# A change to a kernel

A Trainium2 kernel in raw Bass. Each change is traced through the code before it is run; then its result is given, and at the end why.

## The inputs

The reference program's inputs, by name, type and shape:

~~~text
x: float32 [3327, 256]
adj: int32 [3327, 3327]
L0_gnn_W_w: float32 [256, 256]
L0_gnn_W_b: float32 [256]
L0_gnn_a: float32 [64, 1]
L0_ffn_Wq: float32 [1024, 256]
L0_ffn_bq: float32 [1024]
L0_ffn_ln_g: float32 [128]
L0_ffn_ln_b: float32 [128]
L0_ffn_keys0: float32 [128, 64]
L0_ffn_keys1: float32 [128, 64]
L0_ffn_expert_down: float32 [16384, 256]
L0_ffn_expert_up: float32 [16384, 256]
~~~

## The kernel

This version passes the check below. Parts that the changes do not touch are left out, as marked.

~~~python
import concourse.bass as bass
from concourse import mybir
from contextlib import ExitStack
FP32 = mybir.dt.float32
FP16 = mybir.dt.float16
BF16 = mybir.dt.bfloat16
FP8 = mybir.dt.float8e4
U8 = mybir.dt.uint8
U16 = mybir.dt.uint16
U32 = mybir.dt.uint32
ALU = mybir.AluOpType
ACT = mybir.ActivationFunctionType
AX = mybir.AxisListType
P = 128
N = 3327
T = (N + P - 1) // P
NP = T * P
LAST = N - (T - 1) * P
D = 256
KC = D // P
H = 8
HD = D // H
HA = HD + 1
XC = 4 * HA
HT = T // 2
HN = HT * P
PASSES = 2 * H
RSCALE = 64.0
# ... lines 29 to 34 left out
def chain(eng, sem, per=0, turn=0):
    n = [0]
    def link(ins, wait=True):
        n[0] += 1
        ins.then_inc(sem, 1)
        if wait:
            if per:
                hold(eng, sem, turn * per + n[0])
            else:
                eng.wait_ge(sem, n[0])
        return ins
    link.n = n
    return link
def hold(eng, sem, value):
    eng.wait_ge(sem, value)
# ... lines 50 to 52 left out
        last = nc.tensor.matmul(o, lhs[a], rhs[b], start=start and n == 0, stop=stop and n == 2)
# ... lines 54 to 56 left out
def project(nc, x, adj, w, wb, a, identity, scratch_u, scratch_x, keep):
    with ExitStack() as ctx:
        sb = lambda n, s, d=FP32: ctx.enter_context(nc.sbuf_tensor(n, s, d))
        pb = lambda n, s, d=FP32: ctx.enter_context(nc.psum_tensor(n, s, d))
        sem = lambda n: ctx.enter_context(nc.semaphore(n))
        PARTS = 4
        cut = [HT * n // PARTS * 2 for n in range(PARTS)] + [T]
        W = D + 2 * H
        xs = sb("p_xs", [P, T, D])
        ident = sb("p_ident", [P, P])
        wn = sb("p_wn", [P, KC, D])
# ... lines 68 to 77 left out
        xh = [sb(f"p_xh{n}", [P, D]) for n in range(2)]
        xhT = [[sb(f"p_xhT{s}{n}", [P, KC, P], FP16) for n in range(2)] for s in range(2)]
        haug = sb("p_haug", [P, T, H, HA])
# ... lines 81 to 85 left out
        tv = sb("p_tv", [P, T, H])
        t1 = sb("p_t1", [P, T, H])
        bexp = sb("p_bexp", [P, T, H])
        dexp = sb("p_dexp", [P, T, H])
# ... lines 90 to 96 stand in the diff
        ps_b = pb("p_psb", [P, 512])
        ps_s = pb("p_pss", [P, 512])
        z_done, in_w, in_x = sem("p_zeroed"), sem("p_in_w"), [sem(f"p_inx{n}") for n in range(PARTS)]
        wt_done, waug_done, st_done = sem("p_wt"), sem("p_waug"), sem("p_stats")
        dv, std_done = sem("p_dv"), sem("p_std")
        xh_done, xt_done, high, low = sem("p_xh"), sem("p_xt"), sem("p_high"), sem("p_low")
        mm_done, out_done = sem("p_mm"), sem("p_out")
        dm_done, m_bc = sem("p_dm"), sem("p_mbc")
        arg_done, exp_done, scaled, u_st, x_st = sem("p_arg"), sem("p_exp"), sem("p_scaled"), sem("p_ust"), [sem("p_xst0"), sem("p_xst1")]
        pad_done, hs_done, nv_done = sem("p_pad"), sem("p_hs"), sem("p_nv")
        prod_b, prod_d, xb_high, xb_low = sem("p_prodb"), sem("p_prodd"), sem("p_xbh"), sem("p_xbl")
        with nc.Block() as block:
            @block.sync
            def _(sp):
                for n in range(PARTS):
                    if n == PARTS - 1:
                        sp.wait_ge(z_done, 1)
                        sp.dma_start(xs[:, cut[n]:T - 1, :], x[cut[n] * P:(T - 1) * P, :].rearrange("(t p) d -> p t d", p=P)).then_inc(in_x[n], 16)
                        sp.dma_start(xs[0:LAST, T - 1, :], x[(T - 1) * P:N, :]).then_inc(in_x[n], 16)
                    else:
                        sp.dma_start(xs[:, cut[n]:cut[n + 1], :], x[cut[n] * P:cut[n + 1] * P, :].rearrange("(t p) d -> p t d", p=P)).then_inc(in_x[n], 16)
                sp.wait_ge(out_done, T + 2)
# ... lines 119 to 129 stand in the diff
                v.memset(xs[:, T - 1, :], 0.0).then_inc(z_done, 1)
                v.memset(ablk[:], 0.0).then_inc(z_done, 1)
                v.memset(ones[:], 1.0).then_inc(z_done, 1)
                v.memset(ones16[:], 1.0).then_inc(z_done, 1)
                v.memset(haug[:, :, :, HD], 1.0).then_inc(z_done, 1)
                for n in range(PARTS):
                    dve.wait_ge(in_x[n], 32 if n == PARTS - 1 else 16)
                    with dve.Fori(cut[n], cut[n + 1]) as t:
                        v.bn_stats(st[:, bass.ds(t, 1), :].rearrange("p a c -> p (a c)"),
                                   xs[:, bass.ds(t, 1), :].rearrange("p a d -> p (a d)")).then_inc(st_done, 1)
# ... lines 140 to 145 left out
                for k in range(KC):
                    dve.wait_ge(wt_done, k + 1)
                    link(v.tensor_scalar(waug[0][:, k, :], ps_w[k][:, 0:W], RSCALE, None, ALU.mult))
                    v.scalar_tensor_tensor(waug[1][:, k, :], ps_w[k][:, 0:W], RSCALE, waug[0][:, k, :],
                                           ALU.mult, ALU.subtract).then_inc(waug_done, 1)
# ... lines 151 to 153 left out
                v.scalar_tensor_tensor(bias[1][:], brow[:], RSCALE, bias[0][:], ALU.mult, ALU.subtract).then_inc(waug_done, 1)
                dve.wait_ge(std_done, 1)
                link(v.reciprocal(rstd[:], rstd[:]))
                def normal(t, s):
                    dve.wait_ge(xt_done, t + 1)
                    v.tensor_scalar(xh[s][:], xs[:, bass.ds(t, 1), :].rearrange("p a d -> p (a d)"),
                                    mv[:, bass.ds(t, 1), 0], rstd[:, bass.ds(t, 1)],
                                    ALU.subtract, ALU.mult).then_inc(xh_done, 1)
                def lows(t, s):
                    dve.wait_ge(high, t + 1)
                    v.tensor_tensor(xhT[s][1][:], ps_t[s][:, 0:D].rearrange("p (c n) -> p c n", c=KC), xhT[s][0][:],
                                    ALU.subtract).then_inc(low, 1)
# ... lines 166 to 175 left out
                v.tensor_scalar(dmx[:], ident[0:2 * H, 0:2 * H], mx[:, 0:1], None, ALU.mult).then_inc(dm_done, 1)
# ... lines 177 to 179 left out
                link(v.tensor_tensor(bexp[:], uv[:, :, H:2 * H], mb, ALU.subtract), wait=False)
# ... lines 181 to 188 left out
                def product(h):
                    if h >= 2:
                        dve.wait_ge(xb_low, 2 * (h - 1))
                    v.tensor_tensor(prod[h % 2][0], haug[:, :, h, :], bc(bexp[:, :, h], HA), ALU.mult).then_inc(prod_b, 1)
                product(0)
                for h in range(H):
                    if h + 1 < H:
# ... lines 196 to 204 stand in the diff
            @block.gpsimd
            def _(pool):
                g = nc.gpsimd
                for s in range(2):
                    g.memset(keep.stage[s][:, N:NP], 0.0).then_inc(pad_done, 1)
                pool.wait_ge(pad_done, 2)
                for n in range(PARTS):
                    pool.wait_ge(in_x[n], 32 if n == PARTS - 1 else 16)
# ... lines 213 to 215 left out
                for h in range(H):
                    if h >= 2:
                        pool.wait_ge(xb_low, 2 * (h - 1))
                    g.tensor_tensor(prod[h % 2][1], haug[:, :, h, :], bc(dexp[:, :, h], HA), ALU.mult).then_inc(prod_d, 1)
            @block.scalar
            def _(act):
                s_ = nc.scalar
                s_.dma_start(wn[:], w.rearrange("(c p) d -> p c d", p=P)).then_inc(in_w, 16)
                s_.dma_start(ident[:], identity).then_inc(in_w, 16)
                s_.dma_start(brow[0:1, 0:D], wb.unsqueeze(0)).then_inc(in_w, 16)
# ... lines 226 to 234 left out
                def highs(t, s):
                    act.wait_ge(xt_done, t + 3)
                    act.wait_ge(mm_done, t + 1)
                    s_.activation(xhT[s][0][:], ps_t[s][:, 0:D].rearrange("p (c n) -> p c n", c=KC), ACT.Copy).then_inc(high, 1)
                def outs(t, s):
# ... lines 240 to 243 left out
                    s_.activation(uvT[:, bass.ds(t * P, P)], ps_w[s][0:2 * H, 0:P], ACT.Copy, scale=1.0 / RSCALE).then_inc(out_done, 1)
                highs(0, 0)
                with act.Fori(0, HT - 1) as i:
# ... lines 247 to 253 left out
                s_.activation(dexp[:], bexp[:], ACT.Exp, scale=0.2).then_inc(exp_done, 1)
                act.wait_ge(exp_done, 1)
                s_.activation(bexp[:], bexp[:], ACT.Exp).then_inc(exp_done, 1)
                act.wait_ge(arg_done, 3)
                s_.activation(keep.a[:].rearrange("p h t -> p t h"), t1[:], ACT.Exp)
# ... lines 259 to 270 stand in the diff
                pe.wait_ge(in_w, 16 * (4 + 2 * H))
                pe.wait_ge(z_done, 5)
                for k in range(KC):
                    for c in range(KC):
                        t_.transpose(ps_w[k][:, c * P:(c + 1) * P], wn[:, c, k * P:(k + 1) * P], ident[:])
                    for c in range(KC):
                        last = t_.matmul(ps_w[k][:, D:W], wn[:, c, k * P:(k + 1) * P], ablk[:, c, :],
                                         start=c == 0, stop=c == KC - 1)
                    last.then_inc(wt_done, 1)
                for c in range(KC):
                    last = t_.matmul(ps_b[0:1, 0:2 * H], bcol[:, c:c + 1], ablk[:, c, :], start=c == 0, stop=c == KC - 1)
                last.then_inc(wt_done, 1)
                pe.wait_ge(waug_done, KC + 1)
# ... lines 284 to 312 left out
                t_.matmul(ps_s[:, 0:2 * H], ones[0:2 * H, :], dmx[:], start=True, stop=True).then_inc(m_bc, 1)
                pe.wait_ge(out_done, T + 2)
                pe.wait_ge(arg_done, 1)
                for t in range(T):
                    rows = LAST if t == T - 1 else P
# ... lines 318 to 320 left out
def adjacency(nc, adj, identity, keep):
    with ExitStack() as ctx:
        sb = lambda n, s, d=FP32: ctx.enter_context(nc.sbuf_tensor(n, s, d))
        pb = lambda n, s, d=FP32: ctx.enter_context(nc.psum_tensor(n, s, d))
        sem = lambda n: ctx.enter_context(nc.semaphore(n))
        ident32 = sb("a_id32", [P, P])
        ident = sb("a_ident", [P, P], BF16)
        xd, stage = keep.xd, keep.stage
# ... lines 329 to 335 left out
        in_id, id_done, in_adj = sem("a_inid"), sem("a_id"), keep.in_adj
        tr, tr_out, copied, mm, raw_done, add_done, stage_free = (sem("a_tr"), sem("a_trout"), sem("a_copied"), sem("a_mm"),
                                                                sem("a_raw"), sem("a_add"), sem("a_sfree"))
        with nc.Block() as block:
            @block.sync
            def _(sp):
                sp.dma_start(ident32[:], identity).then_inc(in_id, 16)
            @block.gpsimd
            def _(pool):
                g = nc.gpsimd
                def load(t, s, rows=P):
                    g.dma_start(stage[s][0:rows, 0:N], adj[bass.ds(t * P, rows), :]).then_inc(in_adj[s], 16)
# ... lines 348 to 365 left out
            def _(dve):
                v = nc.vector
                dve.wait_ge(in_id, 16)
                v.tensor_copy(ident[:], ident32[:]).then_inc(id_done, 1)
                v.nop().then_inc(copied, 2)
                with dve.Fori(0, HT) as i:
                    for s in range(2):
                        t = 2 * i + s
                        dve.wait_ge(copied, t + 1)
                        dve.wait_ge(mm, t + 1)
# ... lines 376 to 380 left out
            def _(act):
                s_ = nc.scalar
                act.nop().then_inc(add_done, 2)
                with act.Fori(0, HT) as i:
                    for s in range(2):
                        t = 2 * i + s
                        act.wait_ge(mm, t + 3)
# ... lines 388 to 393 left out
            def _(pe):
                t_ = nc.tensor
                pe.nop().then_inc(mm, 2)
                pe.wait_ge(id_done, 1)
                def transposes(t, s, loads):
                    pe.wait_ge(in_adj[s], 16 * loads)
                    for n, (g0, w) in enumerate(groups):
                        if not (isinstance(t, int) and t == 0):
                            pe.wait_ge(tr_out, NG * (t - 1) + n + 1)
                        for k in range(w):
                            last = t_.transpose(ps_t[n][:, k * P:(k + 1) * P], stage[s][:, (g0 + k) * P:(g0 + k + 1) * P], ident[:])
                        last.then_inc(tr, 1)
                def products(t, s):
                    hold(pe, tr_out, NG * (t + 1))
# ... lines 408 to 414 stand in the diff
                with pe.Fori(0, HT - 1) as i:
                    transposes(2 * i + 1, 1, i + 1)
                    pe.wait_ge(add_done, 2 * i + 1)
# ... lines 418 to 426 left out
def attention(nc, scratch_u, scratch_x, keep):
    with ExitStack() as ctx:
        sb = lambda n, s, d=FP32: ctx.enter_context(nc.sbuf_tensor(n, s, d))
        pb = lambda n, s, d=FP32: ctx.enter_context(nc.psum_tensor(n, s, d))
        sem = lambda n: ctx.enter_context(nc.semaphore(n))
        PER = 3
# ... lines 433 to 440 stand in the diff
        raw = rest[:, 0:HT * XC].rearrange("p (t c) -> p t c", c=XC)
        comb = rest[:, HT * XC:HT * XC + 2 * HT * HA].rearrange("p (t k a) -> p t k a", k=2, a=HA)
        acc = pb("g_acc", [P, NB, 512])
        loaded = [sem("g_in0"), sem("g_in1")]
        signs, made, ready, free, evac, summed, pl = (sem("g_signs"), sem("g_made"), sem("g_ready"), sem("g_free"), sem("g_evac"),
                                                      sem("g_summed"), sem("g_pl"))
# ... lines 447 to 450 left out
        before = [max(m for m in range(-2 * T, n) if buf[m % (2 * T)] is buf[n]) for n in range(2 * T)]
        assert min(before) >= -CREDIT
        with nc.Block() as block:
            @block.sync
# ... lines 455 to 461 stand in the diff
                    load(p, h, s)
                for s in range(2):
                    load(s, s, s)
                with sp.Fori(1, H // 2) as q:
                    for s in range(2):
                        turn(2 * q + s, 2 * q + s, s)
                with sp.Fori(0, H // 2) as q:
# ... lines 469 to 471 left out
            def _(act):
                s_ = nc.scalar
                full = (NB - 1) * PER
                def masks(r, s, columns):
                    for j in columns:
                        n = s * T + j
                        if j == 0:
                            act.wait_ge(loaded[s], 48 * (r + 1))
                        if by_act[n]:
                            hold(act, free, 2 * T * r + before[n] + 1 + CREDIT)
                            s_.activation(buf[n][:], ub[s], ACT.Sign, bias=nv[s][:, j:j + 1], scale=-1.0, saturate=False).then_inc(signs, 1)
                def copy_out(p):
                    act.wait_ge(free, CREDIT + T * (p + 1))
                    act.wait_ge(summed, p + 1)
                    s_.activation(raw[:, 0:full, :].rearrange("p (b t) c -> p b (t c)", t=PER),
                                  acc[:, 0:NB - 1, 0:PER * XC], ACT.Copy).then_inc(evac, 1)
                    s_.activation(raw[:, full:HT, :].rearrange("p t c -> p (t c)"),
                                  acc[:, NB - 1, 0:(HT - full) * XC], ACT.Copy).then_inc(evac, 1)
# ... lines 490 to 502 left out
            def _(dve):
                v = nc.vector
                A2, D2 = 2 * (T - BY_DVE), 2 * BY_DVE
                with dve.Fori(0, 2) as half:
                    with dve.Fori(0, H // 2) as q:
# ... lines 508 to 511 left out
                        for n in range(2 * T):
                            s, j = n // T, n % T
                            if j == 0:
                                dve.wait_ge(loaded[s], 16 * 3 * (H // 2) * half + 48 * q + 48)
# ... lines 516 to 525 left out
            def _(pe):
                t_ = nc.tensor
                pe.nop().then_inc(free, CREDIT)
                pe.nop().then_inc(evac, 2)
                with pe.Fori(0, PASSES // 2) as r:
                    for n in range(2 * T):
                        s, j = n // T, n % T
                        if j == 0:
                            pe.wait_ge(loaded[s], 48 * (r + 1))
                            pe.wait_ge(evac, 2 * (2 * r + s) + 2)
                        hold(pe, ready, 2 * T * r + n + 1)
# ... lines 537 to 543 stand in the diff
                g = nc.gpsimd
                g.nop().then_inc(summed, 1)
                with pool.Fori(0, 2) as half:
                    with pool.Fori(0, H) as h:
                        p = H * half + h
                        rr = raw.rearrange("p t (k a d) -> p t k a d", k=2, a=2)
                        at = keep.adjd[:, bass.ds(half * HT, HT), bass.ds(h, 1), :].rearrange("p t a d -> p t (a d)")
# ... lines 551 to 555 left out
                        link(g.tensor_tensor(comb[:, :, 1], at, comb[:, :, 1], ALU.subtract))
                        ah = keep.a[:, bass.ds(h, 1), bass.ds(half * HT, HT)].rearrange("p a t -> p (a t)")
                        ch = keep.c[:, bass.ds(h, 1), bass.ds(half * HT, HT)].rearrange("p a t -> p (a t)")
                        link(g.tensor_tensor(comb[:, :, 0], comb[:, :, 0], bc(ah, HA), ALU.mult), wait=False)
                        link(g.tensor_tensor(comb[:, :, 1], comb[:, :, 1], bc(ch, HA), ALU.mult))
                        link(g.tensor_tensor(at, comb[:, :, 0], comb[:, :, 1], ALU.add))
def residual(nc, ctx, x, identity, keep, scratch_x1, yT, weights):
    sb = lambda n, s, d=FP32: ctx.enter_context(nc.sbuf_tensor(n, s, d))
    pb = lambda n, s, d=FP32: ctx.enter_context(nc.psum_tensor(n, s, d))
    sem = lambda n: ctx.enter_context(nc.semaphore(n))
    B = 2
    NB = T // B
    PARTS = 4
    cut = [NB * n // PARTS * B for n in range(PARTS)] + [T]
    ident = sb("r_ident", [P, P])
    xs = sb("r_xs", [P, T, D])
    flag = sb("r_flag", [P, T, H])
# ... lines 573 to 579 stand in the diff
    SL = 4
    y = [sb(f"r_y{s}", [P, D]) for s in range(SL)]
    ps = weights.banks[0:SL]
    in_id, zeroed, stored = sem("r_inid"), sem("r_z"), sem("r_stored")
    in_x = [sem(f"r_inx{n}") for n in range(PARTS)]
    fl, num, div, added, neg, ex, x1_done, stats, scales, std, y_done, tr, high, low = (
        sem("r_fl"), sem("r_num"), sem("r_div"), sem("r_added"), sem("r_neg"), sem("r_ex"), sem("r_x1"), sem("r_stats"), sem("r_scales"),
        sem("r_std"), sem("r_y"), sem("r_tr"), sem("r_high"), sem("r_low"))
    with nc.Block() as block:
        @block.sync
        def _(sp):
            for n in range(PARTS):
                if n == PARTS - 1:
                    sp.wait_ge(zeroed, 1)
                    sp.dma_start(xs[:, cut[n]:T - 1, :], x[cut[n] * P:(T - 1) * P, :].rearrange("(t p) d -> p t d", p=P)).then_inc(in_x[n], 16)
                    sp.dma_start(xs[0:LAST, T - 1, :], x[(T - 1) * P:N, :]).then_inc(in_x[n], 16)
                else:
                    sp.dma_start(xs[:, cut[n]:cut[n + 1], :], x[cut[n] * P:cut[n + 1] * P, :].rearrange("(t p) d -> p t d", p=P)).then_inc(in_x[n], 16)
            sp.dma_start(ident[:], identity).then_inc(in_id, 16)
            for n in range(PARTS):
                sp.wait_ge(x1_done, cut[n + 1] // B)
                sp.dma_start(scratch_x1[cut[n] * P:cut[n + 1] * P, :].rearrange("(t p) d -> p t d", p=P), xs[:, cut[n]:cut[n + 1], :]).then_inc(stored, 16)
            sp.wait_ge(stored, 16 * PARTS)
            sp.wait_ge(weights.loaded, weights.loads_count)
        @block.gpsimd
        def _(pool):
# ... lines 606 to 609 left out
            with pool.Fori(0, NB) as b:
                row = keep.adjd[:, bass.ds(B * b, B)]
                g.tensor_tensor(fall[:], hsum, bc(flag[:, bass.ds(B * b, B), :], HA), ALU.mult).then_inc(fl, 1)
# ... lines 613 to 616 left out
        def _(dve):
            v = nc.vector
            v.memset(xs[:, T - 1, :], 0.0).then_inc(zeroed, 1)
            def quotient(b):
# ... lines 621 to 629 left out
                v.tensor_scalar(ng[:, at, :].rearrange("p b d -> p (b d)"), h, 0.0, None, ALU.min).then_inc(neg, 1)
            def add(b):
                at = bass.ds(B * b, B)
                xt, h, e = (t[:, at, :].rearrange("p b d -> p (b d)") for t in (xs, hv, ng))
# ... lines 634 to 637 left out
            def moments(b):
                hold(dve, x1_done, b + 1)
                for n in range(B):
                    v.bn_stats(st[:, bass.ds(B * b + n, 1), :].rearrange("p a c -> p (a c)"),
# ... lines 642 to 656 stand in the diff
            last.then_inc(stats, 1)
            dve.wait_ge(stats, T + 1)
            v.tensor_scalar(rstd[:], mv[:, :, 1], EPS, None, ALU.add).then_inc(scales, 1)
            dve.wait_ge(std, 1)
            v.reciprocal(rstd[:], rstd[:]).then_inc(scales, 1)
            dve.wait_ge(scales, 2)
            def normal(t, s):
                dve.wait_ge(tr, t + 1)
                v.tensor_scalar(y[s][:], xs[:, bass.ds(t, 1), :].rearrange("p a d -> p (a d)"), mv[:, bass.ds(t, 1), 0],
                                rstd[:, bass.ds(t, 1)], ALU.subtract, ALU.mult).then_inc(y_done, 1)
            def lows(t, s):
                hold(dve, high, t + 1)
                v.tensor_tensor(yT[1][:, :, bass.ds(t * P, P)], ps[s][:, 0:D].rearrange("p (c n) -> p c n", c=KC),
                                yT[0][:, :, bass.ds(t * P, P)], ALU.subtract).then_inc(low, 1)
            for t in range(2):
                normal(t, t)
            with dve.Fori(0, (T - 2) // SL) as i:
                for s in range(SL):
                    normal(SL * i + s + 2, (s + 2) % SL)
                    lows(SL * i + s, s)
            for t in range(T - 2, T):
                lows(t, t % SL)
        @block.scalar
# ... lines 680 to 693 stand in the diff
                act.wait_ge(tr, t + SL + 1)
                s_.activation(yT[0][:, :, bass.ds(t * P, P)], ps[s][:, 0:D].rearrange("p (c n) -> p c n", c=KC), ACT.Copy).then_inc(high, 1)
            with act.Fori(0, T // SL) as i:
                for s in range(SL):
# ... lines 698 to 701 left out
        def _(pe):
            t_ = nc.tensor
            weights.tensor(pe)
# ... lines 705 to 735 left out
EA, EB = 32, 8
QUAD = 4
# ... lines 738 to 752 left out
def router_weights(nc, ctx, wq, bq, ln_g, ln_b, keys, down, identity, centre, own, k):
    sb = lambda n, s, d=FP32: ctx.enter_context(nc.sbuf_tensor(n, s, d))
    pb = lambda n, s, d=FP32: ctx.enter_context(nc.psum_tensor(n, s, d))
    sem = lambda n: ctx.enter_context(nc.semaphore(n))
    wn = sb("w_wn", [P, H, D])
    bt = sb("w_bt", [P, H])
    cm = sb("w_cm", [P, P])
# ... lines 760 to 770 left out
    rqf = sb("w_rqf", [P, 2])
    kbh = sb("w_kbh", [3 * H, H, 2 * KEYS], FP16)
    kbl = sb("w_kbl", [3 * H, H, 2 * KEYS], FP16)
# ... lines 774 to 780 stand in the diff
        for n in range(2):
            dma.dma_start(kn[:, n, :], keys[n]).then_inc(got_keys, 16)
        dma.dma_start(gb[:, 0:1], ln_g.unsqueeze(1), allow_slow_non_contiguous=True).then_inc(got_keys, 16)
        dma.dma_start(gb[:, 1:2], ln_b.unsqueeze(1), allow_slow_non_contiguous=True).then_inc(got_keys, 16)
        dma.dma_start(wn[:], wq.rearrange("(h q) d -> q h d", q=QD)).then_inc(got, 16)
        dma.dma_start(bt[:], bq.rearrange("(h q) -> q h", q=QD), allow_slow_non_contiguous=True).then_inc(got, 16)
        dma.dma_start(cm[:], centre).then_inc(got, 16)
        dma.dma_start(dn[:], down[0:EA * EB, :].rearrange("(c p) d -> p c d", p=P)).then_inc(got, 16)
        dma.dma_start(k.own[:], own).then_inc(got, 16)
    link = chain(nc.vector, st)
    def keys_first(dve):
# ... lines 792 to 803 left out
        dve.wait_ge(got_keys, 16 * 5)
        link(v.tensor_copy(k.ident16[:], k.ident[:]), wait=False)
# ... lines 806 to 820 left out
        link(v.tensor_tensor(k.rq[:, 1, :], rqf[:], k.rq[:, 0, :], ALU.subtract), wait=False)
        link(v.tensor_scalar(k.rsq[:, 1:3], half[:], gb[:, 0:1], gb[:, 0:1], ALU.mult, ALU.mult), wait=False)
        link(v.tensor_scalar(tmp[:], tmp[:], gb[:, 1:2], None, ALU.mult))
    def keys_second(dve):
        v = nc.vector
        dve.wait_ge(mm, 2)
        link(v.tensor_copy(kt[:], ps[4][:, 0:2 * KEYS]))
        link(v.tensor_scalar(kgf[:], kt[:], gb[:, 0:1], None, ALU.mult))
        link(v.tensor_copy(k.kg[:, 0, :], kgf[:]))
        link(v.tensor_tensor(k.kg[:, 1, :], kgf[:], k.kg[:, 0, :], ALU.subtract))
        dve.wait_ge(mm, 3)
        v.tensor_copy(k.bsq[:], ps[5][:, 0:2]).then_inc(ev, 1)
    def shifts(dve):
        v = nc.vector
        dve.wait_ge(mm, 4)
        for n in range(4):
            two = lambda t: t[:, 2 * n:2 * n + 2, :].rearrange("p h k -> p (h k)")
            link(v.tensor_copy(two(kbh), ps[n][0:3 * H, :]))
            v.tensor_tensor(two(kbl), ps[n][0:3 * H, :], two(kbh), ALU.subtract).then_inc(ev, 1)
# ... lines 840 to 890 stand in the diff
    with ExitStack() as ctx:
        sb = lambda n, s, d=FP32: ctx.enter_context(nc.sbuf_tensor(n, s, d))
        pb = lambda n, s, d=FP32: ctx.enter_context(nc.psum_tensor(n, s, d))
        sem = lambda n: ctx.enter_context(nc.semaphore(n))
        qT = sb("f_qT", [P, H, GT])
        qq = sb("f_qq", [P, H, GT])
        qh = sb("f_qh", [P, H, GT], FP16)
        ql = sb("f_ql", [P, H, GT], FP16)
        stdx = sb("f_stdx", [P, G, 3 * H], FP16)
        stdT = sb("f_stdT", [3 * H, GT], FP16)
# ... lines 901 to 940 left out
        S_ = {n: sem("f_" + n) for n in (
# ... lines 942 to 944 left out
        in_up = sem("f_inup")
        in_x1, in_mg = [sem("f_inx0"), sem("f_inx1")], sem("f_inmg")
        put = [sem("f_put0"), sem("f_put1")]
        def grp(name, per, g, n):
            return g * per + n
        with nc.Block() as block:
            @block.sync
            def _(sp):
                sp.dma_start(mg[:], merge).then_inc(in_mg, 16)
                for q in range(QUAD):
                    sp.dma_start(k.up[q:P:QUAD], up[0:EA * EB, :].rearrange("(a b) o -> a b o", b=EB)).then_inc(in_up, 16)
                for t in range(G):
                    sp.nop().then_inc(put[t], 16)
                def turn(g, rows):
                    for t in range(G):
                        sp.wait_ge(put[t], 16 * g + 16)
                        sp.dma_start(x1[:, t, :], scratch_x1[bass.ds((g * G + t) * P, P), :]).then_inc(in_x1[t], 16)
# ... lines 962 to 971 left out
            def _(pe):
                t_ = nc.tensor
                def queries(g):
# ... lines 975 to 1011 left out
                def transposes(g):
                    pe.wait_ge(S_["masked"], 2 * (g + 1))
                    pe.wait_ge(S_["resd"], G * g + G)
                    for t in range(G):
                        for b in range(BLK):
                            n = t * BLK + b
                            src = wm[:, t * H + 2 * b:t * H + 2 * b + 2, :].rearrange("p h c -> p (h c)")
                            t_.transpose(ps_b[n // 4][0:2 * PAIRS, (n % 4) * P:(n % 4 + 1) * P], src, k.ident[:])
                    for t in range(G):
                        for b in range(BLK):
                            n = t * BLK + b
                            src = em[:, t * H + 2 * b:t * H + 2 * b + 2, :].rearrange("p h c -> p (h c)")
# ... lines 1024 to 1100 left out
            def _(act):
                s_ = nc.scalar
                def queries(g):
# ... lines 1104 to 1129 left out
                def weights(g):
# ... lines 1131 to 1146 left out
                def inner(g):
                    act.wait_ge(S_["prod"], 2 * G * g + 4)
                    for r in range(EB // 2):
                        n = r % 2
                        act.wait_ge(S_["inner"], 4 * g + r + 1)
                        for q in range(QUAD):
                            src = ps_q[n][:].rearrange("p (b m g) -> p b m g", b=2, g=QUAD)[:, :, :, q]
# ... lines 1154 to 1295 left out
            def _(pool):
                g_ = nc.gpsimd
                def prepare(g):
                    for n in range(2):
                        hs = slice(n * H // 2, (n + 1) * H // 2)
                        hold(pool, S_["q_out"], 3 * (H * g + (n + 1) * H // 2) + 6)
                        g_.tensor_tensor(ql[:, hs, :], qT[:, hs, :], qh[:, hs, :], ALU.subtract).then_inc(S_["qls"], 1)
# ... lines 1303 to 1307 left out
                    g_.tensor_tensor(stdx[:, :, 2 * H:], byh, stdx[:, :, 0:H], ALU.subtract).then_inc(S_["stdx"], 1)
# ... lines 1309 to 1335 left out
                def low_weights(g):
                    hold(pool, S_["ones0"], g + 1)
                    g_.tensor_tensor(ob[:], ob[:], wl[:].unsqueeze(1).to_broadcast([KR, EB, KT * GT]), ALU.mult).then_inc(S_["wlow"], 1)
                def arguments(g):
                    pool.wait_ge(S_["sel"], 4 * U * (g + 1))
                    mx = best[:, :, 0]
                    g_.tensor_tensor(be[:], best[:], bc(mx, TOP), ALU.subtract).then_inc(S_["arg"], 1)
                    g_.tensor_tensor(wgt[:], cand[:], bc(mx, PAIRS), ALU.subtract).then_inc(S_["arg"], 1)
# ... lines 1344 to 1364 left out
                with pool.Fori(0, NGRP - 2) as g:
                    turn(g)
                turn(NGRP - 2, False)
                normalise(NGRP - 1)
                low_weights(NGRP - 1)
# ... lines 1370 to 1376 stand in the diff
        k = Keep()
        k.ident = sb("ident", [P, P])
        k.ident16 = sb("ident16", [P, P], FP16)
        k.wq = [sb(f"wqT{n}", [P, KC, H * QD], FP16) for n in range(2)]
        k.bq = sb("bqc", [P, H])
        k.kg = sb("kg", [P, 2, 2 * KEYS], FP16)
        k.kb = sb("kb", [3 * H, H, 2 * KEYS], FP16)
        k.rq = sb("rq", [P, 2, 2], FP16)
# ... lines 1385 to 1387 left out
        k.own = sb("own", [P, QUAD])
        k.down = [sb(f"downT{n}", [P, KC, EB, EA, QUAD], FP16) for n in range(2)]
        with ExitStack() as gnn:
            sb = lambda n, s, d=FP32: gnn.enter_context(nc.sbuf_tensor(n, s, d))
            keep = Keep()
            keep.adjd = sb("adjd", [P, T, H, HA])
            keep.a = sb("a_all", [P, H, T])
# ... lines 1395 to 1401 stand in the diff
            project(nc, x, adj, w, wb, a, identity, scratch_u, scratch_x, keep)
            with ExitStack() as big:
                adjT = big.enter_context(nc.sbuf_tensor("adjT", [P, T, NP // 4], U32))
                keep.col32 = lambda t: adjT[:, :, bass.ds(t * (P // 4), P // 4)]
                keep.adj32 = lambda half, j: adjT[:, j, bass.ds(half * (HN // 4), HN // 4)]
                adjacency(nc, adj, identity, keep)
                attention(nc, scratch_u.rearrange("a h n -> (a h) n"), scratch_x, keep)
            with ExitStack() as both:
                weights = router_weights(nc, both, wq, bq, ln_g, ln_b, (keys0, keys1), down, identity, centre, own, k)
                residual(nc, both, x, identity, keep, scratch_x1, yT, weights)
        k.up = ctx.enter_context(nc.sbuf_tensor("upb", [P, EB, D], FP32))
        k.acts = ctx.enter_context(nc.sbuf_tensor("acts", [P, EB, G * P // QUAD, QUAD], FP32))
# ... lines 1414 to 1424 left out
        args.append(nc.dram_tensor(name, array.shape, _mybir.dt.from_np(array.dtype), kind="ExternalInput").ap())
# ... lines 1426 to 1441 left out
~~~

## The check

Each version is built for the chip and then run in the instruction-level simulator with its race detector on. The run must end, and the outputs must be finite and agree with the reference within bounds. A version can fail by a data race, a semaphore race, a deadlock, NaN or inf, wrong values, a read of memory that it has not written, or a refusal by the build. The simulator fills memory that was never written with NaN and refuses most reads of bytes that still belong to an earlier tile. The race detector takes semaphore waits and drains, with what follows from them, as order. Queue order serves between TensorE's matmuls and transposes, except in the row-tile case below; on another engine it does not order a compute instruction's write after an earlier compute instruction's read, whatever the distance. It also counts as data races, when nothing orders them, two engines on one PSUM bank and 32-partition quadrant, reads included; two matmuls from different row tiles of one tiling mode into one bank and quadrant; and two Pool instructions in which different Q7 cores both read or both write the same 16 partitions, the cores being counted from each operand's start partition. A wait on an engine's compute instruction covers its earlier compute instructions. Most reads of SBUF or PSUM bytes last written under another tensor's name are refused, padding included.

## Change 1, to the kernel above

~~~diff
--- before.py
+++ after.py
@@ -90,7 +90,9 @@
         flat = xs[:].rearrange("p t d -> p (t d)")
         prod = [[flat[:, (2 * s + n) * T * HA:(2 * s + n + 1) * T * HA].rearrange("p (t d) -> p t d", d=HA) for n in range(2)]
                 for s in range(2)]
-        xb = [sb(f"p_xb{s}", [P, T, XC], FP16) for s in range(2)]
+        xb = [sb(f"p_xb{s}", [P, T, 2 * HA], FP16) for s in range(2)]
+        def part(h, n):
+            return keep.xd[:, h] if n else xb[h % 2][:]
         ps_w = [pb(f"p_psw{k}", [P, 512]) for k in range(KC)]
         ps_t = [pb(f"p_pst{k}", [P, 512]) for k in range(2)]
         ps_h = [pb(f"p_psh{k}", [P, 512]) for k in range(2)]
@@ -119,11 +121,12 @@
                 for half in range(2):
                     sp.dma_start(scratch_u[half], uvT[0:H, half * HN:(half + 1) * HN]).then_inc(u_st, 16)
                 for h in range(H):
-                    sp.wait_ge(xb_low, 2 * (h + 1))
-                    sp.dma_start(scratch_x[h], xb[h % 2][:].rearrange("p t c -> p (t c)")).then_inc(x_st[h % 2], 16)
+                    for n in range(2):
+                        sp.wait_ge(xb_low, 2 * h + n + 1)
+                        sp.dma_start(scratch_x[h, :, n], part(h, n)).then_inc(x_st[h % 2], 16)
                 sp.wait_ge(u_st, 32)
                 for s in range(2):
-                    sp.wait_ge(x_st[s], 16 * (H // 2))
+                    sp.wait_ge(x_st[s], 32 * (H // 2))
             @block.vector
             def _(dve):
                 v = nc.vector
@@ -196,9 +199,8 @@
                         product(h + 1)
                     for n in range(2):
                         dve.wait_ge(xb_high, 2 * h + n + 1)
-                        c = 2 * n * HA
-                        v.tensor_tensor(xb[h % 2][:, :, c + HA:c + 2 * HA], prod[h % 2][n], xb[h % 2][:, :, c:c + HA],
-                                        ALU.subtract).then_inc(xb_low, 1)
+                        o = part(h, n)
+                        v.tensor_tensor(o[:, :, HA:2 * HA], prod[h % 2][n], o[:, :, 0:HA], ALU.subtract).then_inc(xb_low, 1)
                 v.tensor_scalar(keep.negv[:], uv[:, :, H:2 * H].rearrange("p t h -> p h t"), -1.0, None, ALU.mult).then_inc(nv_done, 1)
                 dve.wait_ge(hs_done, 1)
                 v.tensor_copy(keep.hsum[:], ps_s[:, 0:H * HA]).then_inc(nv_done, 1)
@@ -259,12 +261,10 @@
                 s_.activation(keep.c[:].rearrange("p h t -> p t h"), tv[:], ACT.Exp)
                 for h in range(H):
                     if h >= 2:
-                        act.wait_ge(x_st[h % 2], 16 * (h // 2))
+                        act.wait_ge(x_st[h % 2], 32 * (h // 2))
                     for n, ready in enumerate((prod_b, prod_d)):
                         act.wait_ge(ready, h + 1)
-                        s_.activation(xb[h % 2][:, :, 2 * n * HA:(2 * n + 1) * HA], prod[h % 2][n], ACT.Copy).then_inc(xb_high, 1)
-                    act.wait_ge(xb_low, 2 * (h + 1))
-                    s_.activation(keep.xd[:, :, h, :], xb[h % 2][:, :, 2 * HA:4 * HA], ACT.Copy)
+                        s_.activation(part(h, n)[:, :, 0:HA], prod[h % 2][n], ACT.Copy).then_inc(xb_high, 1)
             @block.tensor
             def _(pe):
                 t_ = nc.tensor
@@ -408,7 +408,7 @@
                     for j in range(T):
                         for k in range(2):
                             last = t_.matmul(ps_d[s][k][:, 0:8 * HA], col[s][:, j, :].bitcast(FP8),
-                                             xd[:, j, 4 * k:4 * k + 4, :].rearrange("p h c -> p (h c)"),
+                                             xd[:, 4 * k:4 * k + 4, j, :],
                                              start=j == 0, stop=j == T - 1)
                     last.then_inc(mm, 1)
                 transposes(0, 0, 1)
@@ -433,8 +433,8 @@
         NB = (HT + PER - 1) // PER
         ub = keep.ub
         nv = [sb(f"g_nv{s}", [P, T]) for s in range(2)]
-        room = keep.xd[:].rearrange("p t h c -> p (t h c)")
-        xo = [room[:, s * T * XC:(s + 1) * T * XC].rearrange("p (t c) -> p t c", c=XC) for s in range(2)]
+        room = keep.xd[:].rearrange("p h t c -> p (h t c)")
+        xo = [room[:, s * T * XC:(s + 1) * T * XC].rearrange("p (n t c) -> p n t c", n=2, t=T) for s in range(2)]
         mask = {True: [sb(f"g_amask{k}", [P, HN], FP8) for k in range(AMASKS)],
                 False: [sb(f"g_dmask{k}", [P, HN], FP8) for k in range(DMASKS)]}
         rest = room[:, 2 * T * XC:].bitcast(FP32)
@@ -455,7 +455,7 @@
             def _(sp):
                 def load(p, h, s):
                     sp.dma_start(ub[s], scratch_u[bass.ds(p, 1), :].partition_broadcast(P)).then_inc(loaded[s], 16)
-                    sp.dma_start(xo[s].rearrange("p t c -> p (t c)"), scratch_x[bass.ds(h, 1)].rearrange("a p n -> p (a n)")).then_inc(loaded[s], 16)
+                    sp.dma_start(xo[s].rearrange("p n t c -> p (n t c)"), scratch_x[bass.ds(h, 1)].rearrange("a p n t c -> p (a n t c)")).then_inc(loaded[s], 16)
                     sp.dma_start(nv[s][:], keep.negv[:, bass.ds(h, 1), :].rearrange("p a t -> p (a t)")).then_inc(loaded[s], 16)
                 def turn(p, h, s):
                     sp.wait_ge(free, CREDIT + T * (p - 1))
@@ -537,7 +537,7 @@
                         for it in range(HT):
                             b, c = it // PER, it % PER
                             last = t_.matmul(acc[:, b, c * XC:(c + 1) * XC], buf[n][:, it * P:(it + 1) * P],
-                                             xo[s][:, j, :], start=(j == 0 and c == 0), stop=j == T - 1, skip_group_check=True)
+                                             xo[s][:, :, j, :], start=(j == 0 and c == 0), stop=j == T - 1, skip_group_check=True)
                         last.then_inc(free, 1)
             @block.gpsimd
             def _(pool):
@@ -573,7 +573,7 @@
     fall = sb("r_fall", [P, B, H, HA])
     rec = sb("r_rec", [P, T, H])
     hv = sb("r_hv", [P, T, D])
-    ng = keep.xd[:].rearrange("p t h c -> p (t h c)").bitcast(FP32)[:, 0:T * D].rearrange("p (t d) -> p t d", d=D)
+    ng = keep.xd[:].rearrange("p h t c -> p (h t c)").bitcast(FP32)[:, 0:T * D].rearrange("p (t d) -> p t d", d=D)
     st = sb("r_st", [P, T, 6])
     mv = sb("r_mv", [P, T, 2])
     rstd = sb("r_rstd", [P, T])
@@ -642,15 +642,17 @@
                                xs[:, bass.ds(B * b + n, 1), :].rearrange("p a d -> p (a d)")).then_inc(stats, 1)
             quotient(0)
             for n in range(PARTS):
-                weights.vector[n](dve)
                 dve.wait_ge(in_x[n], 32 if n == PARTS - 1 else 16)
                 lo, hi = cut[n] // B, min(cut[n + 1] // B, NB - 1)
                 with dve.Fori(lo, hi) as b:
                     quotient(b + 1)
                     add(b)
                     moments(b)
+                if n < PARTS - 1:
+                    weights.vector[n](dve)
             add(NB - 1)
             moments(NB - 1)
+            weights.vector[PARTS - 1](dve)
             dve.wait_ge(stats, T)
             for t in range(T):
                 last = v.bn_aggr(mv[:, t, :], st[:, t, :])
@@ -680,14 +682,18 @@
         def _(act):
             s_ = nc.scalar
             weights.loads(s_)
-            weights.scalar(act)
             def exponential(b):
                 act.wait_ge(neg, b + 1)
                 e = ng[:, bass.ds(B * b, B), :].rearrange("p b d -> p (b d)")
                 s_.activation(e, e, ACT.Exp).then_inc(ex, 1)
-            exponential(0)
-            with act.Fori(1, NB) as b:
-                exponential(b)
+            for n in range(PARTS):
+                exponential(cut[n] // B)
+                with act.Fori(cut[n] // B + 1, cut[n + 1] // B) as b:
+                    exponential(b)
+                if n == 0:
+                    weights.scalar(act)
+                if n == 1:
+                    weights.scalar_queries(act)
             act.wait_ge(scales, 1)
             s_.activation(rstd[:], rstd[:], ACT.Sqrt).then_inc(std, 1)
             def highs(t, s):
@@ -774,7 +780,7 @@
     low_row = sb("w_low", [3 * H, 2])
     dn = sb("w_dn", [P, KC, D])
     ps = [pb(f"w_ps{n}", [P, 512]) for n in range(8)]
-    got_keys = sem("w_gotkeys")
+    got_keys, mq, wide_high, wide_low = sem("w_gotkeys"), sem("w_mq"), sem("w_wideh"), sem("w_widel")
     got, zero, st, mm, sq, ev = (sem("w_got"), sem("w_zero"), sem("w_st"), sem("w_mm"), sem("w_sq"), sem("w_ev"))
     def loads(dma):
         dma.dma_start(k.ident[:], identity).then_inc(got_keys, 16)
@@ -840,51 +846,60 @@
         dve.wait_ge(ev, 5)
         link(v.tensor_scalar(kbl[:], kbl[:], low_row[:, 0:1], None, ALU.mult))
         link(v.scalar_tensor_tensor(k.kb[:], kbh[:], low_row[:, 1:2], kbl[:], ALU.mult, ALU.add), wait=False)
+    wide = lambda part, n: k.wq[part][:, n // 2, (n % 2) * 512:(n % 2 + 1) * 512]
+    rows = lambda c: ps[6 + c][:, 0:D].rearrange("p (a b) -> p b a", b=EB)
     def queries(dve):
         v = nc.vector
-        dve.wait_ge(mm, 5)
         for n in range(4):
-            wide = lambda part: k.wq[part][:, n // 2, (n % 2) * 512:(n % 2 + 1) * 512]
-            link(v.tensor_scalar(wide(0), ps[n][:], RSCALE, None, ALU.mult))
-            v.scalar_tensor_tensor(wide(1), ps[n][:], RSCALE, wide(0), ALU.mult, ALU.subtract).then_inc(ev, 1)
-        dve.wait_ge(mm, 6)
-        v.tensor_copy(k.bq[:], ps[5][:, 0:H]).then_inc(ev, 1)
-        for q in range(QUAD):
-            for c in range(KC):
-                src = ps[6 + c][:, 0:D].rearrange("p (a b) -> p b a", b=EB)
-                link(v.tensor_scalar(k.down[0][:, c, :, :, q], src, RSCALE, None, ALU.mult))
-                v.scalar_tensor_tensor(k.down[1][:, c, :, :, q], src, RSCALE, k.down[0][:, c, :, :, q],
-                                       ALU.mult, ALU.subtract).then_inc(ev, 1)
+            dve.wait_ge(wide_high, n + 1)
+            v.scalar_tensor_tensor(wide(1, n), ps[n][:], RSCALE, wide(0, n), ALU.mult, ALU.subtract).then_inc(wide_low, 1)
+        for n in range(KC * QUAD):
+            c, q = n // QUAD, n % QUAD
+            dve.wait_ge(wide_high, 5 + QUAD * (c + 1))
+            v.scalar_tensor_tensor(k.down[1][:, c, :, :, q], rows(c), RSCALE, k.down[0][:, c, :, :, q],
+                                   ALU.mult, ALU.subtract).then_inc(wide_low, 1)
+    def scalar_queries(act):
+        s_ = nc.scalar
+        act.wait_ge(mq, 2)
+        for n in range(4):
+            s_.activation(wide(0, n), ps[n][:], ACT.Copy, scale=RSCALE).then_inc(wide_high, 1)
+        s_.activation(k.bq[:], ps[5][:, 0:H], ACT.Copy).then_inc(wide_high, 1)
+        for n in range(KC * QUAD):
+            c, q = n // QUAD, n % QUAD
+            s_.activation(k.down[0][:, c, :, :, q], rows(c), ACT.Copy, scale=RSCALE).then_inc(wide_high, 1)
     def scalar(act):
         act.wait_ge(st, 3)
         nc.scalar.activation(nrm[:], nrm[:], ACT.Sqrt).then_inc(sq, 1)
     def tensor(pe):
         t_ = nc.tensor
+        pe.wait_ge(got, 16 * 5)
+        pe.wait_ge(got_keys, 16 * 5)
+        for h in range(H):
+            for c in range(KC):
+                last = t_.matmul(ps[2 * c + h // 4][:, (h % 4) * P:(h % 4 + 1) * P], wn[:, h, c * P:(c + 1) * P], cm[:],
+                                 start=True, stop=True)
+        last.then_inc(mq, 1)
+        t_.matmul(ps[5][:, 0:H], cm[:], bt[:], start=True, stop=True)
+        for c in range(KC):
+            for e in range(KC):
+                last = t_.transpose(ps[6 + c][:, e * P:(e + 1) * P], dn[:, e, c * P:(c + 1) * P], k.ident[:])
+        last.then_inc(mq, 1)
         pe.wait_ge(zero, 9)
         pe.wait_ge(st, 19)
         for n in range(2):
             t_.transpose(ps[4][:, n * KEYS:(n + 1) * KEYS], kz[:, n, :], k.ident[:]).then_inc(mm, 1)
+        pe.wait_ge(wide_high, 5)
         t_.matmul(ps[5][:, 0:2], ones[:], tmp[:], start=True, stop=True).then_inc(mm, 1)
         pe.wait_ge(st, 20)
+        pe.wait_ge(wide_low, 4)
         for h in range(H):
             last = t_.matmul(ps[h // 2][0:3 * H, (h % 2) * 256:(h % 2 + 1) * 256], bsel[:, 3 * H * h:3 * H * (h + 1)], kt[:],
                              start=True, stop=True)
         last.then_inc(mm, 1)
-        pe.wait_ge(ev, 5)
-        pe.wait_ge(got, 16 * 5)
-        for h in range(H):
-            for c in range(KC):
-                last = t_.matmul(ps[2 * c + h // 4][:, (h % 4) * P:(h % 4 + 1) * P], wn[:, h, c * P:(c + 1) * P], cm[:],
-                                 start=True, stop=True)
-        last.then_inc(mm, 1)
-        t_.matmul(ps[5][:, 0:H], cm[:], bt[:], start=True, stop=True)
-        for c in range(KC):
-            for e in range(KC):
-                last = t_.transpose(ps[6 + c][:, e * P:(e + 1) * P], dn[:, e, c * P:(c + 1) * P], k.ident[:])
-        last.then_inc(mm, 1)
     steps = Keep()
     steps.loads, steps.scalar, steps.tensor = loads, scalar, tensor
-    steps.vector = (keys_first, keys_second, shifts, queries)
+    steps.scalar_queries = scalar_queries
+    steps.vector = (keys_first, queries, keys_second, shifts)
     steps.loaded, steps.loads_count, steps.banks = got, 16 * 5, ps
     return steps
 def experts(nc, yT, scratch_x1, merge, up, k, out):
@@ -1370,7 +1385,7 @@
 def program(nc, x, adj, w, wb, a, wq, bq, ln_g, ln_b, keys0, keys1, down, up, identity, centre, own, merge, out):
     with ExitStack() as ctx:
         scratch_u = nc.dram_tensor("scratch_u", [2, H, HN], FP32, kind="Internal").ap()
-        scratch_x = nc.dram_tensor("scratch_x", [H, P, T * XC], FP16, kind="Internal").ap()
+        scratch_x = nc.dram_tensor("scratch_x", [H, P, 2, T, 2 * HA], FP16, kind="Internal").ap()
         scratch_x1 = nc.dram_tensor("scratch_x1", [NP, D], FP32, kind="Internal").ap()
         yT = [ctx.enter_context(nc.sbuf_tensor(f"yT{n}", [P, KC, NP], FP16)) for n in range(2)]
         sb = lambda n, s, d=FP32: ctx.enter_context(nc.sbuf_tensor(n, s, d))
@@ -1395,7 +1410,7 @@
             keep.c = sb("c_all", [P, H, T])
             keep.negv = sb("negv", [P, H, T])
             keep.hsum = sb("hsum", [P, H * HA])
-            keep.xd = sb("xd", [P, T, H, 2 * HA], FP16)
+            keep.xd = sb("xd", [P, H, T, 2 * HA], FP16)
             keep.stage = [yT[0][:, n, :].bitcast(BF16) for n in range(2)]
             keep.in_adj = [gnn.enter_context(nc.semaphore(f"in_adj{n}")) for n in range(2)]
             keep.ub = [yT[0][:, n, :].bitcast(FP32) for n in range(2)]
~~~

### Trace

1. Hunks in order.
   - project: `xb` narrows to `[P, T, 2*HA]`, and `part(h, n)` sends n=1 to `keep.xd[:, h]`.
   - sync: two stores per head into `scratch_x[h, :, n]`; `x_st` final count 32*(H//2).
   - vector: low parts written through `part`.
   - scalar: wait becomes `32 * (h // 2)`; the `xb_low` wait and the copy into `keep.xd` are removed.
   - adjacency: rhs `xd[:, 4k:4k+4, j, :]`.
   - attention: `xo` is `[P, 2, T, 66]`; load and rhs follow.
   - residual: `ng` view; order of weight steps on DVE and ACT.
   - router_weights: semaphores `mq`, `wide_high`, `wide_low`; `queries` split between ACT and DVE; PE does the query matmuls first.
   - program: `scratch_x` and `xd` shapes.

2. Constants: T=26, HA=33, XC=132, HT=13, NB=13. `cut` is 0, 6, 12, 18, 26, so `cut//B` is 0, 3, 6, 9, 13.

3. Shapes of the store. `part(h,1)` is `keep.xd[:, h]`, `[128, 26, 66]`; `scratch_x[h, :, n]` is also `[128, 26, 66]`. Both are FP16. Dim 0 of the SBUF side is the partition dim.

4. Can ACT overwrite `xb[h % 2]` before the old store has read it? At h=2 ACT waits `x_st[0] >= 32`. Only head 0's two stores can have incremented it: head 2's stores need `xb_low >= 5`, which comes after ACT's own head-2 work. The Trainium skill's DMA page warns that two DMAs sharing a semaphore blur intermediate values. Here the wait is for the full sum of both, so 32 means both have landed. At h=4 it is 64, at h=7 `x_st[1] >= 96`; the final 128 is four heads of 32. DVE's write of the low half follows through `xb_high`.

5. The removed `act.wait_ge(xb_low, 2 * (h + 1))` also ordered the copy, and it kept ACT behind DVE. What still holds `prod`? DVE's `product(h)` waits `xb_low >= 2*(h-1)`, as does Pool's; for h=2 that is 2, both lows of head 0, each of which followed ACT's read by `xb_high`. ACT reads `prod` only after `prod_b` or `prod_d` reaches h+1. For h=7 the product waits 12, which is heads 0 to 5. Nothing is left open by the removal.

6. `keep.xd` now has two writers, ACT (columns 0:33) and DVE (33:66), disjoint. DVE reads the high half after `xb_high >= 2h+2`. The store reads it after `xb_low >= 2h+2`. Each head has its own slice, so there is no reuse. The next reader is the adjacency block, after sync's 128 waits and the end of the block; the old copy into `xd` had no semaphore and relied on that same block boundary. All 26 t of all 8 heads are written, both halves.

7. Adjacency rhs: `[128, 4, 66]`, steps 1716 and 1, 264 elements, against `ps_d[s][k][:, 0:8*HA]` with 264 columns. Order is head then (high, low), as the old `(h c)` merge gave. Does the operand break a rule? The partition comes from dim 0, the free size is under 512, and the later steps stay inside the row of 13728 elements. The output is 2-D while the rhs is 3-D with equal counts; no printed line compares those shapes, and the Trainium skill does not say. This remains a small risk about the builder.

8. Attention: `xo[s]` takes 2*26*66 = 3432 elements, equal to T*XC, so `rest` still starts at 6864. The load flattens `[1, P, 2, T, 66]` to `[P, 3432]` on both sides, in order n, t, c. `xo[s][:, :, j, :]` yields (n, c), 132 columns: b high, b low, d high, d low. Pool's `rr` splits `(k a d)` with k=2, a=2, which is the same order. `saturate` and the counts of `loaded` (48) are untouched.

9. `ng`: 13728 FP16 are 6864 FP32 per partition, and T*D = 6656 fits.

10. Residual, ACT against DVE. DVE part 0 runs b=0..2, needing at most exponentials 0..2. ACT does exponentials 0, then 1 and 2, then `weights.scalar`, waiting `st >= 3`, which DVE gives in `keys_first` right after that loop. ACT then does 3..5; DVE part 1 runs b=3..5, with `quotient(6)` at the end, and reaches `queries`. ACT enters `scalar_queries`, waiting only `mq >= 2`. ACT then does 6..8, 9..12. The loop bounds (1,3), (4,6), (7,9), (10,13) cover 13 exponentials once. The exact waits in `add` are left out; the ordering by b supports them whether they ask b+1.

11. PE order. First `got >= 80` and `got_keys >= 80`: five DMAs each, covering `wn`, `bt`, `cm`, `dn`, `k.own` and the five with `k.ident`. Those are all the operands of the moved matmuls. No dependence on `zero` or `st` was lost, since none is a memset operand visible here. `mq` reaches 2 with nothing from ACT or DVE. Next `zero >= 9`, `st >= 19` (end of `keys_first`), transposes to ps[4], then `wide_high >= 5`, `st >= 20`, `wide_low >= 4`.

12. Cycle search. `st` 20 is the first link of `keys_second`, after `mm >= 2`, already given. Is the link count still 20? The new `queries` makes no link, so the call order `keys_first`, `queries`, `keys_second` leaves 19 then 20. `mm` 3 needs `wide_high` 5, from ACT, whose `scalar_queries` itself waits only for `mq`, behind the exponentials and `weights.scalar` of step 10. `mm` 4 needs `wide_low` 4 from `queries`, earlier on DVE than `shifts`. In `shifts`, `ev >= 5` is one from `keys_second` plus four. No cycle.

13. Bank conflicts. DVE reads ps[n] after `wide_high >= n+1`, while ACT goes on to ps[n+1] or ps[5]. For the down rows, DVE waits 9 before reading ps[6], by which time ACT's four reads of it are over and it reads ps[7]; for ps[7] it waits 13, the total of 4+1+8. PE's rewrite of ps[5] waits 5, the increment of the `k.bq` copy. PE's rewrite of ps[0..3] waits `wide_low >= 4`. ps[4] is not used by the query part, and DVE reads it only after `mm >= 2`.

14. Residual's own transposes use banks 0..3 as well. Their lines are left out, but the operand `y` is made by DVE's `normal`, issued after `shifts`. A wait on `y_done` covers DVE's earlier reads of those banks.

15. New operands: ACT `Copy` with `scale=RSCALE` from PSUM to FP16 SBUF; `rows(c)` is `[128, 8, 32]`, matching `k.down[0][:, c, :, :, q]`. DVE's second input is SBUF, so only one comes from PSUM. The high part is rounded first and the low is taken from the same PSUM, so the split keeps its accuracy. `wide` and `rows` use the argument `k`, which no loop rebinds there.

16. Weighing: no fault found. The riskiest new access is PE overwriting banks 0..3 and 5 after the early queries, closed by `pe.wait_ge(wide_low, 4)` and `pe.wait_ge(wide_high, 5)`. The remaining doubt is the builder's view of a 3-D rhs and the omitted lines. The forecast is a pass.

Verdict before the run: it passes the check (chance of passing: 85 in 100).

### Result

The version passed the check.

## Why change 1 passed

A near version failed with a data race:

~~~text
PsumBankConflict: PSUM bank conflict (core 0): DVE READ(w_ps6) and the earlier Activation READ(w_ps6) both use PSUM bank 6, partitions 0-31, and nothing orders them: the earlier instruction is Activation instruction #498 and engine DVE is only synchronized with Activation instructions through #492.
Prior Instruction I-4013 : ACT Activation out=[dt.float16@downT0_set+3:[[2048, 128], [4, 256]]] in=[dt.float32@w_ps6_set:[[512, 128], [1, 8], [8, 32]], 0, 64, 0] func=ActivationFunctionType.Copy  update:S[w_wideh]++1
[cut]
~~~

From that version to this one:

~~~diff
--- before.py
+++ after.py
@@ -855,6 +855,6 @@
             v.scalar_tensor_tensor(wide(1, n), ps[n][:], RSCALE, wide(0, n), ALU.mult, ALU.subtract).then_inc(wide_low, 1)
         for n in range(KC * QUAD):
-            q, c = n // KC, n % KC
-            dve.wait_ge(wide_high, 5 + n + 1)
+            c, q = n // QUAD, n % QUAD
+            dve.wait_ge(wide_high, 5 + QUAD * (c + 1))
             v.scalar_tensor_tensor(k.down[1][:, c, :, :, q], rows(c), RSCALE, k.down[0][:, c, :, :, q],
                                    ALU.mult, ALU.subtract).then_inc(wide_low, 1)
@@ -866,5 +866,5 @@
         s_.activation(k.bq[:], ps[5][:, 0:H], ACT.Copy).then_inc(wide_high, 1)
         for n in range(KC * QUAD):
-            q, c = n // KC, n % KC
+            c, q = n // QUAD, n % QUAD
             s_.activation(k.down[0][:, c, :, :, q], rows(c), ACT.Copy, scale=RSCALE).then_inc(wide_high, 1)
     def scalar(act):
~~~

The easiest place to break is the new split of `queries`: ACT writes `k.down[0]` from `rows(c)`, while DVE reads the same `rows(c)` for `k.down[1]`. Both therefore read `ps[6]` and `ps[7]`.

The skill's PSUM page counts two engines reading one bank and quadrant at once as a collision. Here `c, q = n // QUAD, n % QUAD` makes ACT finish all four reads of `ps[6]` before `ps[7]`. `dve.wait_ge(wide_high, 5 + QUAD * (c + 1))` then holds DVE to 9 for `ps[6]` and 13 for `ps[7]`, the total of 4 + 1 + 8.

The near version alternated banks with `q, c = n // KC, n % KC` and waited only `5 + n + 1`. DVE's first read of `ps[6]` passed at 6, while ACT still had three reads of that bank to come. The message fits: output `downT0_set+3` is q=3, c=0, which is n=6 in that order. Activation #498 is six past #492, likely n=0, so the DVE read is likely the one that waited for 6.

In `router_weights` the other bank handovers after ACT's reads close on `pe.wait_ge(wide_high, 5)`, `pe.wait_ge(wide_low, 4)` and the per-bank waits `n + 1`.

On a chip. No chip run of this version is shown, and a pass in the simulator leaves that open.

The trace in hindsight. The forecast was right. Step 13 decided it: it checked that at 9 ACT's four reads of `ps[6]` are over and that 13 is the total, exactly the point where the near version failed. Recounted: no step that the verdict rests on is false, but three details are. Step 15 says that `rows` uses `k`; it uses `ps`. In step 10 the four loop bounds cover nine exponentials, and the calls before the loops supply the other four. In step 11 `mq` does need something from ACT: the DMAs behind `got` and `got_keys`, which ACT issues first in `weights.loads(s_)`.

Step 7's doubt about a 2-D output with a 3-D rhs is settled, since the build accepted it and the run passed. Step 10 rested partly on the left-out waits of `add`, step 12 on the left-out links of `keys_first` (19 inferred from `pe.wait_ge(st, 19)`), and step 14 on the left-out transposes and their `y_done` wait.

To carry over. When work on one PSUM bank is split between ScalarE and VectorE, check that the second engine's wait covers the first engine's last access to that bank, not just the element it consumes; reads against reads count too.
